# A change to a kernel

A Trainium2 kernel in raw Bass. Each change is traced through the code before it is run; then its result is given, and at the end why.

## The inputs

From the reference program:

~~~python
kernel_name = 'mk_gnn_resnorm_d2_gnn_r8_30dd6c'
~~~

The reference program's inputs, by name, type and shape:

~~~text
x: float32 [6250, 128]
src: int32 [106250]
dst: int32 [106250]
edge_attr_3: float32 [106250, 3]
edge_type_4: int32 [106250]
edge_weight: float32 [106250]
L0_gnn_W_up0: float32 [32, 32]
L0_gnn_W_up1: float32 [32, 32]
L0_gnn_mlp_w0: float32 [8, 64]
L0_gnn_mlp_b0: float32 [64]
L0_gnn_mlp_w1: float32 [64, 64]
L0_gnn_mlp_b1: float32 [64]
L0_gnn_mlp_w2: float32 [64, 128]
L0_gnn_mlp_b2: float32 [128]
L0_gnn_W_out0: float32 [64, 32]
L0_gnn_W_out1: float32 [64, 32]
L1_gnn_W1: float32 [4, 256, 128]
L1_gnn_b1: float32 [4, 128]
L1_gnn_W2: float32 [4, 128, 128]
L1_gnn_b2: float32 [4, 128]
L1_gnn_attn_w: float32 [4, 256]
L1_gnn_attn_b: float32 [4]
L1_gnn_w_ih: float32 [384, 128]
L1_gnn_w_hh: float32 [384, 128]
L1_gnn_b_ih: float32 [384]
L1_gnn_b_hh: float32 [384]
L1_gnn_ln_gamma: float32 [128]
L1_gnn_ln_beta: float32 [128]
~~~

## The kernel

This version passes the check below. Parts that the changes do not touch are left out, as marked.

~~~python
import concourse.bass as bass
from concourse import mybir
from concourse.alu_op_type import AluOpType as ALU
from contextlib import ExitStack
P = 128
N = 6250
E = 106250
H = 128
MUL = 32
NB = 8
T = 4
WIN = 32
TPS = 8
PPS = TPS // 2
SLOTS = 4
STEPS = -(-E // (P * TPS))
TILES = STEPS * TPS
LTILES = TILES + 2 * TPS
NT = -(-N // P)
NP = NT * P
NACC = NP + 16
NACC0 = NP + P
GRP = 7
NG = NT // GRP
PW = H + 1
# ... lines 26 to 28 left out
HALF = P * TPS // 2
# ... lines 30 to 35 left out
def spread(ap, at, n):
    ap = ap.unsqueeze(at)
    shape = list(ap.shape)
    shape[at] = n
    return ap.to_broadcast(shape)
# ... lines 41 to 49 left out
class Mem:
    def __init__(self, nc, ctx):
        self.nc, self.ctx = nc, ctx
    def sb(self, name, shape, dt=f32):
        return self.ctx.enter_context(self.nc.sbuf_tensor(name, shape, dt))
    def ps(self, name, shape, dt=f32):
        return self.ctx.enter_context(self.nc.psum_tensor(name, shape, dt))
# ... lines 57 to 60 left out
def build(nc, a, out):
    top = ExitStack()
    with top:
        m = Mem(nc, top)
        k = dict(
# ... lines 66 to 77 left out
        dram = dict(
            emb=nc.dram_tensor("emb_d", [STEPS + 3, 2 * NB, HALF], f32).ap(),
            node0=nc.dram_tensor("node0_d", [NP, H], f32).ap(),
            p_idx=nc.dram_tensor("p_idx_d", [P, LTILES], u32).ap(),
            q_idx=nc.dram_tensor("q_idx_d", [P, LTILES], u32).ap(),
            key_row=nc.dram_tensor("key_row_d", [STEPS + 2, TPS * P], bf16).ap(),
            x1=nc.dram_tensor("x1_d", [NP, H], f32).ap(),
            x1_t=nc.dram_tensor("x1_t_d", [P, NP], f32).ap(),
            p_tab=nc.dram_tensor("p_tab_d", [NP * T, PW], f32).ap(),
            q_tab=nc.dram_tensor("q_tab_d", [NACC * T, PW], f32).ap(),
        )
        later = update_weights(nc, m)
        with ExitStack() as until_edges1:
            later.update(between_weights(nc, Mem(nc, until_edges1)))
            with ExitStack() as layer0:
                w = layer0_weights(nc, Mem(nc, layer0))
                prepare(nc, a, k, dram, w)
                edges0(nc, a, k, dram, w, later)
                leftover0(nc, a, k, dram, w)
            between(nc, a, k, dram, later)
        k["acc_s"] = m.sb("acc_s", [P, NACC])
        edges1(nc, k, dram)
        leftover1(nc, k, dram)
        update(nc, k, dram, later, out)
def layer0_weights(nc, m):
    return dict(
        w0=m.sb("w0", [2 * NB, P]), b0=m.sb("b0", [P, 1]),
        w1=m.sb("w1", [P, P]), b1=m.sb("b1", [P, 1]),
        w2=m.sb("w2", [P, 2 * P]),
        b2=m.sb("b2", [3, 4 * P], bf16), ones=m.sb("ones", [3, P], bf16),
        y=m.sb("y", [P, TILES, 3]),
        dloc=m.sb("dloc0", [P, LTILES]), left=m.sb("left0", [P, LTILES]),
    )
def between_weights(nc, m):
    return dict(
        out_a=m.sb("out_a", [P, MUL]), out_b=m.sb("out_b", [P, MUL]), att=m.sb("att", [P, 2, T]),
        att_b=m.sb("att_b", [P, T]), w_p=m.sb("w_p", [P, T, PW]), w_q=m.sb("w_q", [P, T, PW]),
        bias_q=m.sb("bias_q", [P, T, PW]),
# ... lines 116 to 122 stand in the diff
def load_later(e, a, w, sem):
    pairs = []
    for c in range(3):
        rows = slice(MUL * c, MUL * (c + 1))
        pairs += [(w["out_a"][rows, :], a["W_out1"][MUL:2 * MUL, :]), (w["out_b"][rows, :], a["W_out1"][0:MUL, :])]
    pairs += [(w["out_a"][3 * MUL:P, :], a["W_out0"][0:MUL, :]), (w["out_b"][3 * MUL:P, :], a["W_out0"][MUL:2 * MUL, :])]
    for part, tab in enumerate((w["w_p"], w["w_q"])):
        rows = slice(H * part, H * (part + 1))
# ... lines 131 to 140 stand in the diff
def split3(e, own, src, hi, mid, lo, rest):
    own.then(e.tensor_copy(hi, src))
    own.then(e.tensor_tensor(rest, src, hi, ALU.subtract))
    own.then(e.tensor_copy(mid, rest))
    own.then(e.tensor_tensor(rest, rest, mid, ALU.subtract))
    own.then(e.tensor_copy(lo, rest))
def prepare(nc, a, k, dram, w):
    with ExitStack() as ctx:
        m = Mem(nc, ctx)
        acc = k["acc"]
# ... lines 151 to 157 left out
        spans = [slice(lo * HALF, hi * HALF) for lo, hi in ((0, SPC // 2), (SPC // 2, SPC))]
# ... lines 159 to 163 left out
        p_idx, q_idx = src_i[:].bitcast(u32), dst_i[:].bitcast(u32)
        n_hit, one = m.sb("n_hit", [P, 2]), m.sb("one", [P, 1])
        norm2 = m.sb("norm2", [P, TILES])
        rows, row = STEPS + 2, TPS * P
        dst_r, type_r = (acc[0:rows, n * row:(n + 1) * row] for n in range(2))
        start_r = acc[0:rows, 2 * row:2 * row + PPS]
        key_r = acc[0:rows, 2 * row + PPS:2 * row + PPS + row // 2].bitcast(bf16)
# ... lines 171 to 175 left out
        x_in = m.sb("x_in", [P, 2, GRP, H])
        x_t = m.sb("x_t", [P, GRP * P])
        tab = m.sb("tab", [P, GRP, H])
        ps_t = m.ps("ps_t", [P, 8, P])
        ps_m = m.ps("ps_m", [P, 8, P])
        ps_n = m.ps("ps_n", [1, 2])
# ... lines 182 to 184 left out
        clear_ok, up_clear, w_clear, gate = (m.sem(n) for n in ("clear_ok", "up_clear", "w_clear", "gate"))
# ... lines 186 to 190 left out
        with nc.Block() as block:
            @block.sync
            def _(e):
                for q in range(ECH):
                    e.dma_start(emb[NB * q:NB * q + NB, :],
                                a["length"][q:q + 1, :].to_broadcast([NB, cols])).then_inc(ld_len, 16)
                e.dma_start(dst_i[:], a["dst"]).then_inc(ld_edge, 16)
                e.dma_start(start_i[:], a["start"].to_broadcast([P, LTILES // 2])).then_inc(ld_edge, 16)
# ... lines 199 to 207 left out
                for half in range(2):
# ... lines 209 to 211 left out
                    e.dma_start(w["w2"][lo:hi, P * half:P * (half + 1)], a["mlp_w2"]).then_inc(ld_w, 16)
                    e.dma_start(w["b0"][lo:hi, :], a["mlp_b0"]).then_inc(ld_w, 16)
                    e.dma_start(w["b1"][lo:hi, :], a["mlp_b1"]).then_inc(ld_w, 16)
                e.dma_start(b2f[:], a["mlp_b2"].to_broadcast([3, P])).then_inc(ld_b2, 16)
# ... lines 216 to 224 left out
                for s in range(3):
                    e.dma_start(dram["emb"][STEPS + s], k["zero"][0:2 * NB, :]).then_inc(stored, 16)
                e.wait_ge(row_ok, 1)
                e.dma_start(dram["key_row"], key_r).then_inc(row_st, 16)
                e.wait_ge(idx_ok, 2)
                e.dma_start(dram["p_idx"], p_idx).then_inc(stored, 16)
                e.dma_start(dram["q_idx"], q_idx).then_inc(stored, 16)
                e.wait_ge(split_ok, 1)
                for r, part in enumerate((b2_hi, b2_mid, b2_lo)):
                    for tile in range(4):
                        e.dma_start(w["b2"][r:r + 1, P * tile:P * (tile + 1)], part[r:r + 1, :])\
# ... lines 236 to 240 left out
            def _(e):
# ... lines 242 to 246 left out
                def node_table(g):
# ... lines 248 to 253 left out
                    e.activation(tab[:], ps_m[:, 0:GRP, :], ACT.Copy, scale=float(MUL) ** -0.5)\
                        .then_inc(tab_ok, 1)
                node_table(0)
                with e.Fori(1, EARLY) as g:
                    node_table(g)
                e.wait_ge(g_own, 3)
                for n, span in enumerate(spans):
                    e.wait_ge(clip_ok, n + 1)
                    e.activation(emb[:, span], emb[:, span], ACT.Square, bias=centre[:], scale=float(NB - 1))\
                        .then_inc(s_own, 1)
                    e.wait_ge(s_own, n + 1)
                    e.activation(emb[:, span], emb[:, span], ACT.Exp, scale=-0.5).then_inc(exp_ok, 1)
                e.wait_ge(norm_ok, 1)
                e.activation(norm2[:], norm2[:], ACT.Sqrt).then_inc(root_ok, 1)
                with e.Fori(EARLY, NG) as g:
                    node_table(g)
            @block.gpsimd
            def _(e):
                own = Own(e, g_own)
                e.memset(w_up[:], 0.0).then_inc(up_clear, 1)
                own.then(e.memset(k["ident"][:], 0.0))
                own.then(e.affine_select(out=k["ident"][:], in_=k["ident"][:], compare_op=ALU.not_equal,
                                         fill=1.0, base=0, pattern=[[-1, P]], channel_multiplier=1))
                own.then(e.iota(centre_i[:], pattern=[[0, 1]], base=0, channel_multiplier=1))
                e.iota(k["part"][:], pattern=[[0, 1]], base=0, channel_multiplier=1,
                       allow_small_or_imprecise_dtypes=True)
                e.iota(k["iota"][:], pattern=[[1, T * P]], base=0, channel_multiplier=0,
                       allow_small_or_imprecise_dtypes=True)
                e.memset(w["w0"][:], 0.0).then_inc(w_clear, 1)
                e.memset(w["w1"][:], 0.0).then_inc(w_clear, 1)
                e.memset(w["w2"][:], 0.0).then_inc(w_clear, 1)
                e.memset(k["zero"][:], 0.0).then_inc(clear_ok, 1)
                x_g = a["x"].rearrange("(t p) f -> p t f", p=P)
                node0_g = dram["node0"].rearrange("(t p) f -> p t f", p=P)
                def load(g, h):
                    e.dma_start(x_in[:, h], x_g[:, bass.ds(g * GRP, GRP), :]).then_inc(ld_x[h], 16)
                def load_again(g, h):
                    e.wait_ge(tr_ok, g - 1)
                    e.sem_inc(gate, 1)
                    load(g, h)
                def store(g):
                    e.wait_ge(tab_ok, g + 1)
                    e.sem_inc(gate, 1)
                    e.dma_start(node0_g[:, bass.ds(g * GRP, GRP), :], tab[:]).then_inc(tab_st, 16)
                for g in range(2):
                    load(g, g)
                with e.Fori(0, (NG - 3) // 2) as i:
# ... lines 301 to 308 left out
            def _(e):
# ... lines 310 to 312 left out
                own.then(e.tensor_scalar(centre[:], centre_i[:], -1.0, None, ALU.mult))
# ... lines 314 to 318 left out
                own.then(e.tensor_tensor(vec2, vec, vec, ALU.mult))
                e.tensor_reduce(norm2[:], vec2, AX.X, ALU.add).then_inc(norm_ok, 1)
# ... lines 321 to 325 left out
                own.then(e.tensor_tensor(dst_r.rearrange(by_pair, q=PPS), dst_r.bitcast(i32).rearrange(by_pair, q=PPS),
                                         spread(start_r.bitcast(i32), 2, 2 * P), ALU.subtract))
                e.scalar_tensor_tensor(key_r, dst_r, float(T), type_r.bitcast(i32), ALU.mult, ALU.add)\
# ... lines 329 to 331 left out
                pairs = "p (g t) -> p g t"
                own.did(e.scalar_tensor_tensor(p_idx, srcf[:], float(T), k["typef"][:], ALU.mult, ALU.add))
# ... lines 334 to 339 left out
                e.sem_inc(idx_ok, 2)
                for n, span in enumerate(spans):
                    e.wait_ge(exp_ok, n + 1)
                    e.scalar_tensor_tensor(emb[:, span], emb[:, span], float(NB) ** 0.5, mask[:, span],
                                           ALU.mult, ALU.mult).then_inc(emb_ok, 1)
# ... lines 345 to 353 left out
                e.sem_inc(hits_ok, 1)
# ... lines 355 to 361 left out
                e.sem_inc(split_ok, 1)
# ... lines 363 to 387 left out
def start_registers(e, tag):
    return [e.alloc_register(f"{tag}_start{p}") for p in range(PPS)]
def run_starts(e, k, j, regs):
    e.load(regs, k["start"][0:1, bass.ds(j * PPS, PPS)])
    return [e.snap(r, min_val=0, max_val=N) for r in regs]
def gather_loop(e, idx, idx_in, table, buf, landed, used, gate):
    slots = len(landed)
    with e.Fori(0, STEPS // slots) as i:
        for h in range(slots):
            e.wait_ge(idx_in[h], i * 16 + 16)
            e.sem_inc(gate, 1)
            e.wait_ge(used, i * slots + (h + 1))
            e.sem_inc(gate, 1)
            for t in range(TPS):
# ... lines 402 to 404 left out
                ).then_inc(landed[h], 16)
# ... lines 406 to 413 left out
        last = e.matmul(ps_w[:, 2 * t:2 * t + 2, :], h2[:, t * P:(t + 1) * P], w["w2"][:], start=False,
                        stop=t % 2 == 1)
# ... lines 416 to 440 left out
def edges0(nc, a, k, dram, w, later):
    with ExitStack() as ctx:
        m = Mem(nc, ctx)
        idx = m.sb("idx0", [P, SLOTS, TPS], u32)
# ... lines 445 to 451 left out
        ps_a = m.ps("ps_a", [P, 2, 4, P])
        idx_in, emb_in, landed = m.sems("idx_in", SLOTS), m.sems("emb_in", 2), m.sems("landed", SLOTS)
        used, gate, h1_mm, h1_ok, h2_mm, h2_ok, w_mm, half_ok, plain_ok, ws_ok, y_ok, own, sum_mm, acc_own = (
            m.sem(n) for n in ("used", "gate0", "h1_mm", "h1_ok", "h2_mm", "h2_ok", "w_mm", "half_ok", "plain_ok",
# ... lines 456 to 458 left out
        with nc.Block() as block:
            @block.sync
            def _(e):
                def load_idx(j, u):
                    e.dma_start(idx[:, u, :], src_v[:, bass.ds(j * TPS, TPS)]).then_inc(idx_in[u], 16)
# ... lines 464 to 472 left out
                with e.Fori(0, STEPS // SLOTS - 1) as i:
                    for u in range(SLOTS):
                        load_emb(i * SLOTS + u, u % 2)
                        e.wait_ge(landed[u], i * (16 * TPS) + 16 * TPS)
# ... lines 477 to 480 left out
                for h in range(2):
                    e.wait_ge(emb_in[h], 16 * (STEPS // 2 + 2 - h))
# ... lines 483 to 486 left out
            def _(e):
                def silu(out, ps, bias, mm, ok, value):
                    e.wait_ge(mm, value)
                    e.activation(out[:], ps[:], ACT.Silu, bias=bias[:]).then_inc(ok, 1)
# ... lines 491 to 507 left out
            def _(e):
# ... lines 509 to 528 left out
                e.sem_inc(acc_own, 2)
                e.sem_inc(plain_ok, 1)
                with e.Fori(0, STEPS // 2) as i:
                    for h in range(2):
                        e.wait_ge(half_ok, i * 2 + (h + 1))
                        e.wait_ge(acc_own, i * 2 + (h + 1))
# ... lines 535 to 541 left out
                        sums(h, 1).then_inc(sum_mm, 1)
            @block.vector
            def _(e):
# ... lines 545 to 549 left out
                def add(j, h):
                    e.load([reg], k["start"][0:1, bass.ds(j * PPS, 1)])
                    at = acc[:, :, bass.ds(e.snap(reg, min_val=0, max_val=N), P)]
                    e.wait_ge(sum_mm, j + 1)
                    e.wait_ge(acc_own, j + 2)
                    e.tensor_tensor(at, at, ps_a[:, h, 0:2, :], ALU.add).then_inc(acc_own, 1)
                def messages(i, u, before):
                    j, h = i * SLOTS + u, u % 2
                    wt, x, mine = tiles_of(ps_w[:, h]), tiles_of(gx[:, u]), msgs[h]
                    s, v, y = x[:, :, 0, :], x[:, :, 1:4, :], w["y"][:, bass.ds(j * TPS, TPS), :]
                    e.wait_ge(landed[u], i * (16 * TPS) + 16 * TPS)
                    e.wait_ge(w_mm, j + 1)
                    mine.ws_product(e, wt, s).then_inc(ws_ok, 1)
                    mine.w0_product(e, wt, s)
                    mine.vy_product(e, v, y).then_inc(own, 1)
                    mine.w2_product(e, wt, v).then_inc(half_ok, 1)
                    e.wait_ge(own, j * 3 + 1)
                    mine.dot_sum(e, 1).then_inc(own, 1)
                    e.wait_ge(half_ok, j + 1)
                    e.sem_inc(used, 1)
# ... lines 570 to 572 left out
                    mine.dot_sum(e, 2).then_inc(own, 1)
                    e.wait_ge(own, j * 3 + 3)
                    mine.w3_product(e, wt).then_inc(plain_ok, 1)
                    one_hot(j + 1, 1 - h)
                e.sem_inc(used, SLOTS)
# ... lines 578 to 584 left out
                e.wait_ge(acc_own, STEPS + 2)
class Turns:
    def __init__(self, turn, gate):
        self.turn, self.gate = turn, gate
    def length(self, plan):
        return sum(x[0] * self.length(x[1]) if isinstance(x[0], int) else 1 for x in plan)
    def emit(self, e, name, plan, done=0, index=()):
        for x in plan:
# ... lines 593 to 598 left out
            else:
                who, work = x
                if who == name:
                    e.wait_ge(self.turn, done + 1)
                    e.sem_inc(self.gate, 1)
                    work(e, index).then_inc(self.turn, 1)
                done = done + 1
def run_if_left(nc, k, m, layer, plan):
    turns = Turns(m.sem("turn"), m.sem("turn_gate"))
    with nc.Block() as block:
        def part(name):
            def run(e):
                flag = e.alloc_register(f"left{layer}_{name}")
                e.load([flag], k["n_left"][0:1, layer:layer + 1])
                with e.If_ne(flag, 0):
                    if name == "sync":
                        e.sem_inc(turns.turn, 1)
# ... lines 616 to 620 left out
def arrived(e, sem, value, turn_nop):
    e.wait_ge(sem, value)
    e.sem_inc(turn_nop, 1)
    return e.nop()
def gather_all(e, idx, table, buf, sem):
    for t in range(TPS):
        e.indirect_dma_start(out=buf[:, t, :], out_offset=None, in_=table,
                             in_offset=bass.IndirectOffsetOnAxis(ap=idx[:, t:t + 1], axis=0)).then_inc(sem, 16)
def leftover0(nc, a, k, dram, w):
    with ExitStack() as ctx:
        m = Mem(nc, ctx)
        idx, emb = m.sb("idx_l", [P, TPS], u32), m.sb("emb_l", [2 * NB, HALF])
# ... lines 633 to 635 left out
        ps_h, ps_w, ps_a = m.ps("ps_hl", [P, HALF]), m.ps("ps_wl", [P, TPS, H]), m.ps("ps_al", [P, 2, P])
# ... lines 637 to 640 left out
        def load(e, index):
            j, = index
            e.dma_start(emb[:], dram["emb"][bass.ds(j, 1)].rearrange("s r n -> (s r) n")).then_inc(in_l, 16)
            e.dma_start(idx[:], src_v[:, bass.ds(j * TPS, TPS)]).then_inc(in_l, 16)
# ... lines 645 to 667 left out
        def add(e, index):
# ... lines 669 to 683 left out
def leftover1(nc, k, dram):
    with ExitStack() as ctx:
        m = Mem(nc, ctx)
        idx, idx_q = m.sb("idx_r", [P, TPS], u32), m.sb("idx_rq", [P, TPS], u32)
        gp, gq = m.sb("gp_r", [P, TPS, PW]), m.sb("gq_r", [P, TPS, PW])
        hid, score = m.sb("hid_r", [P, TPS, H]), m.sb("score_r", [P, TPS])
        sc_t = m.sb("sc_tr", [P, TPS, T])
        hot, hot_n = m.sb("hot_r", [P, TPS, T * P]), m.sb("hot_nr", [P, TPS, P])
        at_key, at_node = m.sb("at_key", [P, TPS]), m.sb("at_node_r", [P, TPS])
        ps_g, ps_s = m.ps("ps_gr", [P, T * P]), m.ps("ps_sr", [T, P])
        in_r, gather_r, nop = m.sem("in_r"), m.sem("gather_r"), m.sem("nop_r")
        def load(e, index):
            j, = index
            cols = bass.ds(j * TPS, TPS)
            e.dma_start(idx[:], dram["p_idx"][:, cols]).then_inc(in_r, 16)
# ... lines 699 to 724 left out
        def add(e, index):
            at = k["acc"][:, bass.ds(index[1] * (T * P), T * P)]
            at_s = k["acc_s"][0:T, bass.ds(index[1] * P, P)]
# ... lines 728 to 738 left out
def between(nc, a, k, dram, later):
    with ExitStack() as ctx:
# ... lines 741 to 752 left out
        w_clear, w_ok, x_ld, x_used, o_mm, sum_ok, var_ok, root_ok, x1_ok, gate = (
# ... lines 754 to 764 left out
        with nc.Block() as block:
            @block.sync
            def _(e):
                pad = (NACC - NP) * T
                e.dma_start(dram["q_tab"][NP * T:NACC * T, :], k["zero"][0:pad, 0:PW]).then_inc(z_st, 16)
                for s in (*p_st, *q_st, x1_st, xt_st):
                    e.sem_inc(s, 16)
                def store_x1(g):
                    e.wait_ge(x1_ok, g + 1)
                    e.dma_start(x1_g[:, bass.ds(g * GRP, GRP), :], x1[:]).then_inc(x1_st, 16)
                def store_x1_t(g):
                    e.wait_ge(t1_ok, g + 1)
                    e.dma_start(dram["x1_t"][:, bass.ds(g * (GRP * P), GRP * P)], x1_t[:]).then_inc(xt_st, 16)
# ... lines 778 to 796 left out
            def _(e):
                e.memset(w_out[:], 0.0).then_inc(w_clear, 1)
                acc = k["acc"][:, 0:2 * NACC0].rearrange("p (b n) -> p b n", b=2)
                e.sem_inc(o_mm, 1)
                e.sem_inc(x_used, 1)
                def load(g):
                    e.wait_ge(x_used, g + 1)
                    e.sem_inc(gate, 1)
                    e.dma_start(x_in[:], x_g[:, bass.ds(g * GRP, GRP), :]).then_inc(x_ld, 16)
                def copy(g):
                    e.wait_ge(o_mm, g + 1)
                    e.tensor_copy(sums[:], acc[:, :, bass.ds(g * (GRP * P), GRP * P)]).then_inc(sums_ok, 1)
# ... lines 809 to 844 left out
            def _(e):
# ... lines 846 to 868 left out
                for s in (p_ok, q_ok):
                    e.sem_inc(s, 1)
# ... lines 871 to 882 left out
            def _(e):
                e.wait_ge(w_clear, 1)
                for c in range(3):
                    rows, vec = slice(MUL * c, MUL * (c + 1)), slice(MUL + c, MUL + c + 3 * (MUL - 1) + 1, 3)
# ... lines 887 to 892 left out
                e.tensor_copy(w_q[:, :, H], att[:, 1, :]).then_inc(w_ok, 1)
# ... lines 894 to 897 left out
                def residual(g):
# ... lines 899 to 901 left out
                    e.scalar_tensor_tensor(x1[:], ps_o[:, 0:GRP, :], 1.0 / ((2 * MUL) ** 0.5 * 16.0), x_in[:],
                                           ALU.mult, ALU.add).then_inc(sum_ok, 1)
                def statistics(g, tiles):
                    if tiles.start == 0:
                        e.wait_ge(sum_ok, g * 4 + 1)
                        e.sem_inc(x_used, 1)
# ... lines 908 to 911 left out
                def variance(g):
                    e.wait_ge(sum_ok, g * 4 + 2)
                    e.sem_inc(gate_v, 1)
# ... lines 915 to 918 left out
                    e.tensor_scalar(rstd[:], mv[:, :, 1], LN_EPS, None, ALU.add).then_inc(var_ok, 1)
# ... lines 920 to 931 left out
                def clear(g):
                    e.wait_ge(sums_ok, g + 1)
                    e.tensor_copy(acc[:, :, bass.ds(g * (GRP * P), GRP * P)], zeros)
                def receiver(g, t):
                    e.wait_ge(q_mm, g * GRP + (t + 1))
                    for n, piece in enumerate(pieces):
                        if t == piece.start:
                            e.wait_ge(q_st[n], g * 16 + 16)
                    e.tensor_tensor(q_buf[:, t, :].rearrange("p (b n) -> p b n", b=2), ps_q[:, :, 0:2 * PW],
                                    bias, ALU.add).then_inc(q_ok, 1)
# ... lines 942 to 944 left out
                with e.Fori(0, NG - 1) as g:
# ... lines 946 to 950 left out
def norm_stats(e, x, stats, mv, rstd, own, at, var_ok, gate):
    for t in range(GRP):
        last = e.bn_stats(stats[:, t, :], x[:, t, :])
    last.then_inc(own, 1)
    e.wait_ge(own, at + 1)
    e.sem_inc(gate, 1)
    for t in range(GRP):
        last = e.bn_aggr(mv[:, t, :], stats[:, t, :])
    last.then_inc(own, 1)
    e.wait_ge(own, at + 2)
    e.tensor_scalar(rstd[:], mv[:, :, 1], LN_EPS, None, ALU.add).then_inc(var_ok, 1)
def norm_apply(e, x, out, mv, rstd, tiles=slice(0, GRP)):
    for t in range(tiles.start, tiles.stop):
        last = e.tensor_scalar(out[:, t, :], x[:, t, :], mv[:, t, 0:1], rstd[:, t:t + 1],
                               ALU.subtract, ALU.mult)
    return last
def edges1(nc, k, dram):
    with ExitStack() as ctx:
        m = Mem(nc, ctx)
        QT = TPS // 2
        idx = m.sb("idx1", [P, SLOTS, TPS], u32)
        gp = m.sb("gp", [P, SLOTS, TPS, PW])
        win = m.sb("win", [P, 2, PPS, PW])
        key_row = m.sb("key_row", [P, 2, TPS * P], bf16)
        hot = m.sb("hot1", [P, 2, TPS, P])
        hot_n = m.sb("hot_n", [P, 2, TPS, WIN])
# ... lines 977 to 1026 stand in the diff
            @block.gpsimd
            def _(e):
# ... lines 1029 to 1046 stand in the diff
                    for t in range(QT * q, QT * (q + 1)):
                        last = e.matmul(ps_e[:, t, 0:PW], hot_x[:, h, t, :], win[:, h, t // 2, :],
                                        start=True, stop=True)
                    last.then_inc(e_mm, 1)
                e.wait_ge(hx_ok, 1)
                e.wait_ge(win_in[0], 16 * PPS)
                for q in range(2):
                    receivers(0, q)
                with e.Fori(0, STEPS // 2) as i:
                    for h in range(2):
                        e.wait_ge(hx_ok, i * 2 + (h + 2))
                        e.wait_ge(win_in[1 - h], i * (16 * PPS) + 16 * PPS * (1 + h))
                        for q in range(2):
                            e.wait_ge(pre_ok, i * 4 + (2 * h + q + 1))
                            receivers(1 - h, q)
                        e.wait_ge(hot_ok, i * 2 + (h + 1))
                        for q in range(2):
                            e.wait_ge(hid_ok, i * 4 + (2 * h + q + 1))
                            for t in range(QT * q, QT * (q + 1)):
# ... lines 1066 to 1074 stand in the diff
                def rows_hot(h, value):
                    e.wait_ge(row_in[h], value)
                    e.tensor_scalar(hot_x[:, h].rearrange("p t n -> p (t n)"), key_row[:, h, :], k["part"][:], None,
                                    ALU.is_equal).then_inc(hx_ok, 1)
                def one_hot(tiles, h):
                    e.tensor_tensor(hot_n[:, h], spread(k["iota"][:, 0:WIN], 1, TPS),
                                    spread(k["dloc"][:, tiles], 2, WIN), ALU.is_equal)
                    e.tensor_tensor(hot_t[:, h], spread(k["iota"][:, 0:T], 1, TPS),
                                    spread(k["typef"][:, tiles], 2, T), ALU.is_equal)
                    e.tensor_tensor(hot[:, h], spread(k["iota"][:, 0:P], 1, TPS),
                                    spread(k["key"][:, tiles], 2, P), ALU.is_equal).then_inc(hot_ok, 1)
                regs = start_registers(e, "sum1")
                def adds(j, h):
                    starts = run_starts(e, k, j, regs)
# ... lines 1089 to 1099 stand in the diff
                    for q in range(2):
                        mine = slice(QT * q, QT * (q + 1))
                        e.wait_ge(e_mm, j * 2 + (q + 1))
                        e.tensor_tensor(hid[:, h, mine, :], ps_e[:, mine, 0:PW], gp[:, u, mine, :],
                                        ALU.add).then_inc(pre_ok, 1)
                    rows_hot(h, i * (16 * SLOTS // 2) + 16 * (u // 2 + 2))
                    e.wait_ge(pre_ok, j * 2 + 2)
                    e.sem_inc(used, 1)
                    if before:
# ... lines 1109 to 1123 stand in the diff
                    for u in range(SLOTS):
                        edge_rows(i, u, True)
                adds(STEPS - 1, 1)
                for s in (acc_own, score_own):
                    e.wait_ge(s, STEPS * PPS + 1)
def update(nc, k, dram, later, out):
    with ExitStack() as ctx:
        m = Mem(nc, ctx)
        half_n = GRP * P // 2
        w2, b2, w_ih, w_hh, b_ih, b_hh, gamma, beta = (later[n] for n in (
            "w2", "b2", "w_ih", "w_hh", "b_ih", "b_hh", "gamma", "beta"))
        b_rz = m.sb("b_rz", [P, 2])
        x1_t, agg_t = m.sb("x1_tu", [P, 2, half_n]), m.sb("agg_t", [P, 2, half_n])
        r, z, cand, diff, both, new_t = (m.sb(n + "_u", [P, 2, half_n]) for n in (
            "r", "z", "cand", "diff", "both", "new_t"))
        x1, x1_beta, new, mid, y = (m.sb(n + "_u", [P, GRP, H]) for n in ("x1", "x1_beta", "new", "mid", "y"))
        stats, mv, rstd = m.sb("stats_u", [P, GRP, 6]), m.sb("mv_u", [P, GRP, 2]), m.sb("rstd_u", [P, GRP])
        ps_a, ps_n = m.ps("ps_au", [P, 2, 512]), m.ps("ps_nu", [P, 8, P])
        ps_r, ps_z, ps_i, ps_h = (m.ps(f"ps_{n}u", [P, 512])[:, 0:half_n] for n in "rzih")
# ... lines 1143 to 1153 left out
        with nc.Block() as block:
            @block.sync
            def _(e):
                e.sem_inc(xt_used, 2)
                e.sem_inc(x_used, 1)
                with e.Fori(0, NG) as g:
                    rows = bass.ds(g * GRP, GRP)
                    e.wait_ge(xt_used, g * 2 + 2)
                    e.dma_start(x1_t[:], dram["x1_t"][:, bass.ds(g * (GRP * P), GRP * P)]
                                .rearrange("p (b n) -> p b n", b=2)).then_inc(xt_ld, 16)
                    e.wait_ge(x_used, g + 1)
                    e.dma_start(x1[:], x1_g[:, rows, :]).then_inc(x_ld, 16)
            @block.gpsimd
            def _(e):
                def both_sum(g, b):
                    e.wait_ge(tanh_ok, g * 2 + (b + 1))
                    e.tensor_tensor(both[:, b, :], x1_t[:, b, :], cand[:, b, :], ALU.add).then_inc(both_ok, 1)
                def beta_sum(g):
                    e.wait_ge(x_ld, g * 16 + 16)
                    e.wait_ge(res_ok, g + 1)
                    e.tensor_tensor(x1_beta[:], x1[:], spread(beta[:], 1, GRP), ALU.add).then_inc(beta_ok, 1)
                    e.wait_ge(beta_ok, g + 1)
                    e.sem_inc(x_used, 1)
# ... lines 1177 to 1179 left out
                def group(g, norm):
# ... lines 1181 to 1186 left out
                    e.sem_inc(xt_used, 1)
# ... lines 1188 to 1191 left out
                def store(g):
                    e.wait_ge(out_ok, g + 2)
                    e.sem_inc(gate_p, 1)
                    e.dma_start(out_g[:, bass.ds(g * GRP, GRP), :], y[:]).then_inc(out_st, 16)
# ... lines 1196 to 1198 left out
                with e.Fori(1, NG) as g:
# ... lines 1200 to 1205 left out
            def _(e):
                def gates(g, b):
                    for out_s, ps, bias, n in ((r, ps_r, b_rz[:, 0:1], 1), (z, ps_z, b_rz[:, 1:2], 2)):
                        e.wait_ge(gate_mm, g * 8 + (b * 4 + n))
                        e.activation(out_s[:, b, :], ps, ACT.Sigmoid, bias=bias).then_inc(rz_ok, 1)
                    e.wait_ge(cand_ok, g * 2 + (b + 2))
                    e.activation(cand[:, b, :], cand[:, b, :], ACT.Tanh, bias=b_ih[:, 2:3]).then_inc(tanh_ok, 1)
                def sums(g, b):
                    e.wait_ge(a_mm, g * 2 + (b + 1))
                    e.activation(agg_t[:, b, :], ps_a[:, b, 0:half_n], ACT.Copy).then_inc(a_ok, 1)
                def nodes(g):
# ... lines 1217 to 1222 left out
                e.preload_act_table(ACT.Sigmoid)
# ... lines 1224 to 1226 left out
                with e.Fori(0, NG - 1) as g:
                    group(g)
                    sums(g + 1, 0)
                    sums(g + 1, 1)
                    nodes(g)
                group(NG - 1)
                nodes(NG - 1)
            @block.tensor
            def _(e):
                acc = k["acc"][:].rearrange("p (n t) -> p t n", t=T)
                def sums(g):
                    for b in range(2):
# ... lines 1239 to 1245 stand in the diff
                    for b in range(2):
                        e.wait_ge(a_ok, g * 2 + (b + 1))
                        for ps, free, value, parts in (
                                (ps_r, rz_ok, g * 4 + (2 * b + 1), ((agg_t, w_ih, 0), (x1_t, w_hh, 0))),
                                (ps_z, rz_ok, g * 4 + (2 * b + 2), ((agg_t, w_ih, 1), (x1_t, w_hh, 1))),
                                (ps_h, mul_ok, g * 2 + (b + 1), ((x1_t, w_hh, 2),)),
                                (ps_i, cand_ok, g * 2 + (b + 1), ((agg_t, w_ih, 2),))):
                            e.wait_ge(free, value)
                            for s, (x, wt, c) in enumerate(parts):
                                last = e.matmul(ps, wt[:, c * H:(c + 1) * H], x[:, b, :], start=s == 0,
# ... lines 1256 to 1265 left out
                e.sem_inc(rz_ok, 2)
                for s in (mul_ok, cand_ok, out_ok, res_ok, new_used):
                    e.sem_inc(s, 1)
# ... lines 1269 to 1272 left out
                with e.Fori(1, NG - 1) as g:
# ... lines 1274 to 1279 left out
            def _(e):
                NORM = 6
                def candidate(g, b):
                    e.wait_ge(rz_ok, g * 4 + (2 * b + 3))
                    e.wait_ge(gate_mm, g * 8 + (4 * b + 3))
                    e.scalar_tensor_tensor(cand[:, b, :], ps_h, b_hh[:, 2:3], r[:, b, :], ALU.add, ALU.mult)\
# ... lines 1286 to 1288 left out
                    e.tensor_tensor(cand[:, b, :], cand[:, b, :], ps_i, ALU.add).then_inc(cand_ok, 1)
                def blend(g, b):
# ... lines 1291 to 1293 left out
                    if b:
                        e.sem_inc(xt_used, 1)
                    e.wait_ge(rz_ok, g * 4 + (2 * b + 4))
                    e.tensor_tensor(diff[:, b, :], diff[:, b, :], z[:, b, :], ALU.mult).then_inc(own_f, 1)
                    e.wait_ge(own_f, g * 4 + (2 * b + 2))
                    e.wait_ge(both_ok, g * 2 + (b + 1))
                    e.tensor_tensor(new_t[:, b, :], both[:, b, :], diff[:, b, :], ALU.add).then_inc(new_t_ok, 1)
# ... lines 1301 to 1303 left out
                def norms(g):
# ... lines 1305 to 1307 left out
                    e.sem_inc(new_used, 1)
                    e.tensor_tensor(mid[:], mid[:], spread(gamma[:], 1, GRP), ALU.mult).then_inc(own_n, 1)
                    e.wait_ge(own_n, g * NORM + 4)
                    e.wait_ge(beta_ok, g + 1)
                    e.tensor_tensor(mid[:], mid[:], x1_beta[:], ALU.add).then_inc(res_ok, 1)
# ... lines 1313 to 1327 left out
                e.tensor_tensor(b_rz[:], b_ih[:, 0:2], b_hh[:, 0:2], ALU.add).then_inc(b_ok, 1)
# ... lines 1329 to 1383 left out
~~~

## The check

Each version is built for the chip and then run in the instruction-level simulator with its race detector on. The run must end, and the outputs must be finite and agree with the reference within bounds. A version can fail by a data race, a semaphore race, a deadlock, NaN or inf, wrong values, a read of memory that it has not written, or a refusal by the build. The simulator fills memory that was never written with NaN and refuses most reads of bytes that still belong to an earlier tile.

## Change 1, to the kernel above

~~~diff
--- before.py
+++ after.py
@@ -116,7 +116,7 @@
     )
 def update_weights(nc, m):
     return dict(
-        w2=m.sb("w2_1", [P, T, H]), b2=m.sb("b2_1", [T, H]), w_ih=m.sb("w_ih", [P, 3 * H]),
+        w2=m.sb("w2_1", [P, T, H]), b2=m.sb("b2_1", [P, H]), w_ih=m.sb("w_ih", [P, 3 * H]),
         w_hh=m.sb("w_hh", [P, 3 * H]), b_ih=m.sb("b_ih", [P, 3]), b_hh=m.sb("b_hh", [P, 3]),
         gamma=m.sb("gamma", [P, H]), beta=m.sb("beta", [P, H]),
     )
@@ -131,10 +131,11 @@
         pairs += [(w["att"][:, part, :], a["attn_wT"][rows, :]),
                   (tab[:, :, 0:H], a["W1"][:, rows, :].rearrange("t i o -> i t o"))]
     pairs += [(w["bias_q"][:, :, 0:H], spread(a["b1"], 0, P)), (w["att_b"][:], a["attn_b"].to_broadcast([P, T])),
-              (w["w2"][:], a["W2"].rearrange("t i o -> i t o")), (w["b2"][:], a["b2"]),
+              (w["w2"][:], a["W2"].rearrange("t i o -> i t o")),
               (w["w_ih"][:], a["w_ihT"]), (w["w_hh"][:], a["w_hhT"]), (w["b_ih"][:], a["b_ihT"]),
               (w["b_hh"][:], a["b_hhT"]), (w["gamma"][:], a["gamma"].to_broadcast([P, H])),
               (w["beta"][:], a["beta"].to_broadcast([P, H]))]
+    pairs += [(w["b2"][WIN * p:WIN * p + T, :], a["b2"]) for p in range(PPS)]
     for to, source in pairs:
         e.dma_start(to, source).then_inc(sem, 16)
     return len(pairs)
@@ -977,50 +978,35 @@
         hot_t = m.sb("hot_t", [P, 2, TPS, T])
         hot_x = m.sb("hot_x", [P, 2, TPS, P])
         hid = m.sb("hid", [P, 2, TPS, PW])
-        score, sc = m.sb("score", [P, 2, TPS]), m.sb("sc", [P, TPS, T])
+        score, sc = m.sb("score", [P, 2, TPS]), m.sb("sc", [P, 2, PPS, WIN])
         ps_e = m.ps("ps_e", [P, TPS, 2 * P])
         ps_g = m.ps("ps_g", [P, 2, PPS, P])
-        ps_s = m.ps("ps_s", [T, 2, PPS, P])
+        ps_s = m.ps("ps_s", [P, 2, PPS, WIN])
         idx_in, landed = m.sems("idx_in1", SLOTS), m.sems("landed1", SLOTS)
         win_in, row_in = m.sems("win_in", 2), m.sems("row_in", 2)
-        (used, gate, hot_ok, hx_ok, e_mm, pre_ok, score_ok, hid_ok, sc_ok, sum_mm, acc_own, score_own) = (
+        (used, gate, hot_ok, hx_ok, e_mm, pre_ok, score_ok, hid_ok, sc_ok, sum_mm, acc_own, score_own, zero_ok) = (
             m.sem(n + "_1") for n in ("used", "gate", "hot_ok", "hx_ok", "e_mm", "pre_ok", "score_ok", "hid_ok",
-                                      "sc_ok", "sum_mm", "acc_own", "score_own"))
+                                      "sc_ok", "sum_mm", "acc_own", "score_own", "zero_ok"))
         with nc.Block() as block:
+            def load_windows(e, regs, j, h):
+                for p, start in enumerate(run_starts(e, k, j, regs)):
+                    e.dma_start(win[:, h, p, :], dram["q_tab"][bass.ds(start * T, P), :]).then_inc(win_in[h], 16)
+            def load_row(e, j, h):
+                e.dma_start(key_row[:, h, :], dram["key_row"][bass.ds(j, 1), :].to_broadcast([P, TPS * P]))\
+                    .then_inc(row_in[h], 16)
+            def load_idx(e, j, u):
+                e.dma_start(idx[:, u, :], dram["p_idx"][:, bass.ds(j * TPS, TPS)]).then_inc(idx_in[u], 16)
             @block.sync
             def _(e):
                 regs = start_registers(e, "window")
-                def load_windows(j, h):
-                    for p, start in enumerate(run_starts(e, k, j, regs)):
-                        e.dma_start(win[:, h, p, :], dram["q_tab"][bass.ds(start * T, P), :]).then_inc(win_in[h], 16)
-                def load_row(j, h):
-                    e.dma_start(key_row[:, h, :], dram["key_row"][bass.ds(j, 1), :].to_broadcast([P, TPS * P]))\
-                        .then_inc(row_in[h], 16)
-                def load_idx(j, u):
-                    e.dma_start(idx[:, u, :], dram["p_idx"][:, bass.ds(j * TPS, TPS)]).then_inc(idx_in[u], 16)
                 for u in range(SLOTS):
-                    load_idx(u, u)
+                    load_idx(e, u, u)
                 for h in range(2):
-                    load_row(h, h)
-                    load_windows(h, h)
+                    load_row(e, h, h)
+                    load_windows(e, regs, h, h)
                 for h in range(2):
                     e.wait_ge(hx_ok, h + 1)
-                    load_row(h + 2, h)
-                with e.Fori(0, STEPS // SLOTS - 1) as i:
-                    for u in range(SLOTS):
-                        h = u % 2
-                        e.wait_ge(e_mm, i * (2 * SLOTS) + (2 * u + 2))
-                        load_windows(i * SLOTS + (u + 2), h)
-                        e.wait_ge(hx_ok, i * SLOTS + (u + 3))
-                        load_row(i * SLOTS + (u + 4), h)
-                        e.wait_ge(landed[u], i * (16 * TPS) + 16 * TPS)
-                        load_idx(i * SLOTS + (u + SLOTS), u)
-                for j in range(STEPS - SLOTS, STEPS):
-                    e.wait_ge(e_mm, 2 * j + 2)
-                    load_windows(j + 2, j % 2)
-                    if j + 4 < STEPS + 2:
-                        e.wait_ge(hx_ok, j + 3)
-                        load_row(j + 4, j % 2)
+                    load_row(e, h + 2, h)
                 for h in range(2):
                     e.wait_ge(win_in[h], 16 * PPS * (STEPS // 2 + 1))
                     e.wait_ge(row_in[h], 16 * (STEPS // 2 + 1))
@@ -1029,18 +1015,35 @@
                 gather_loop(e, idx, idx_in, dram["p_tab"], gp, landed, used, gate)
             @block.scalar
             def _(e):
+                regs = start_registers(e, "window_a")
+                def rows(j, h):
+                    for q in range(2):
+                        e.wait_ge(pre_ok, j * 2 + (q + 1))
+                        mine = slice(QT * q, QT * (q + 1))
+                        e.activation(score[:, h, mine], hid[:, h, mine, H], ACT.Sigmoid).then_inc(score_ok, 1)
+                        e.wait_ge(score_ok, j * 2 + (q + 1))
+                        for t in range(QT * q, QT * (q + 1)):
+                            last = e.activation(hid[:, h, t, 0:H], hid[:, h, t, 0:H], ACT.Relu,
+                                                scale=score[:, h, t:t + 1])
+                        last.then_inc(hid_ok, 1)
                 e.preload_act_table(ACT.Sigmoid)
-                with e.Fori(0, STEPS // 2) as i:
-                    for h in range(2):
-                        for q in range(2):
-                            e.wait_ge(pre_ok, i * 4 + (2 * h + q + 1))
-                            mine = slice(QT * q, QT * (q + 1))
-                            e.activation(score[:, h, mine], hid[:, h, mine, H], ACT.Sigmoid).then_inc(score_ok, 1)
-                            e.wait_ge(score_ok, i * 4 + (2 * h + q + 1))
-                            for t in range(QT * q, QT * (q + 1)):
-                                last = e.activation(hid[:, h, t, 0:H], hid[:, h, t, 0:H], ACT.Relu,
-                                                    scale=score[:, h, t:t + 1])
-                            last.then_inc(hid_ok, 1)
+                with e.Fori(0, STEPS // SLOTS - 1) as i:
+                    for u in range(SLOTS):
+                        h = u % 2
+                        rows(i * SLOTS + u, h)
+                        e.wait_ge(e_mm, i * (2 * SLOTS) + (2 * u + 2))
+                        load_windows(e, regs, i * SLOTS + (u + 2), h)
+                        e.wait_ge(hx_ok, i * SLOTS + (u + 3))
+                        load_row(e, i * SLOTS + (u + 4), h)
+                        e.wait_ge(landed[u], i * (16 * TPS) + 16 * TPS)
+                        load_idx(e, i * SLOTS + (u + SLOTS), u)
+                for j in range(STEPS - SLOTS, STEPS):
+                    rows(j, j % 2)
+                    e.wait_ge(e_mm, 2 * j + 2)
+                    load_windows(e, regs, j + 2, j % 2)
+                    if j + 4 < STEPS + 2:
+                        e.wait_ge(hx_ok, j + 3)
+                        load_row(e, j + 4, j % 2)
             @block.tensor
             def _(e):
                 def receivers(h, q):
@@ -1066,9 +1069,9 @@
                                 e.matmul(ps_g[:, h, t // 2, :], hid[:, h, t, 0:H], hot[:, h, t, :],
                                          start=t % 2 == 0, stop=t % 2 == 1)
                         e.wait_ge(sc_ok, i * 2 + (h + 1))
-                        for t in range(TPS):
-                            last = e.matmul(ps_s[:, h, t // 2, 0:WIN], sc[:, t, :], hot_n[:, h, t, :],
-                                            start=t % 2 == 0, stop=t % 2 == 1)
+                        for n in range(2):
+                            last = e.matmul(ps_s[:, h], sc[:, n].rearrange("p g w -> p (g w)"), hot_n[:, h, n::2, :],
+                                            start=n == 0, stop=n == 1)
                         last.then_inc(sum_mm, 1)
             @block.vector
             def _(e):
@@ -1089,11 +1092,12 @@
                     e.wait_ge(sum_mm, j + 1)
                     for p in range(PPS):
                         at = k["acc"][:, bass.ds(starts[p] * T, P)]
-                        at_s = k["acc_s"][0:T, bass.ds(starts[p], WIN)]
+                        mine = slice(WIN * p, WIN * p + T)
+                        at_s = k["acc_s"][mine, bass.ds(starts[p], WIN)]
                         e.wait_ge(acc_own, j * PPS + (p + 1))
                         e.tensor_tensor(at, at, ps_g[:, h, p, :], ALU.add).then_inc(acc_own, 1)
                         e.wait_ge(score_own, j * PPS + (p + 1))
-                        e.tensor_tensor(at_s, at_s, ps_s[:, h, p, 0:WIN], ALU.add).then_inc(score_own, 1)
+                        e.tensor_tensor(at_s, at_s, ps_s[mine, h, p, :], ALU.add).then_inc(score_own, 1)
                 def edge_rows(i, u, before):
                     j, h = i * SLOTS + u, u % 2
                     e.wait_ge(landed[u], i * (16 * TPS) + 16 * TPS)
@@ -1109,15 +1113,20 @@
                         adds(j - 1, 1 - h)
                     e.wait_ge(score_ok, j * 2 + 2)
                     e.wait_ge(hot_ok, j + 1)
-                    e.tensor_tensor(sc[:], hot_t[:, h], spread(score[:, h, :], 2, T), ALU.mult).then_inc(sc_ok, 1)
+                    for n in range(2):
+                        last = e.tensor_tensor(sc[:, n, :, 0:T], hot_t[:, h, n::2, :],
+                                               spread(score[:, h, n::2], 2, T), ALU.mult)
+                    last.then_inc(sc_ok, 1)
                     one_hot(bass.ds(j * TPS + TPS, TPS), 1 - h)
-                e.memset(k["acc_s"][0:T, :], 0.0)
                 e.sem_inc(used, SLOTS)
-                for s in (acc_own, score_own):
-                    e.sem_inc(s, 1)
                 for h in range(2):
                     rows_hot(h, 16)
                 one_hot(slice(0, TPS), 0)
+                e.memset(sc[:], 0.0).then_inc(zero_ok, 1)
+                e.memset(k["acc_s"][:], 0.0).then_inc(zero_ok, 1)
+                e.wait_ge(zero_ok, 2)
+                for s in (acc_own, score_own):
+                    e.sem_inc(s, 1)
                 for u in range(SLOTS):
                     edge_rows(0, u, u > 0)
                 with e.Fori(1, STEPS // SLOTS) as i:
@@ -1239,7 +1248,7 @@
                         nodes = bass.ds(g * (GRP * P) + b * half_n, half_n)
                         for t in range(T):
                             e.matmul(ps_a[:, b, 0:half_n], w2[:, t, :], acc[:, t, nodes], start=t == 0, stop=False)
-                        e.matmul(ps_a[:, b, 0:half_n], b2[:], k["acc_s"][0:T, nodes], start=False, stop=True)\
+                        e.matmul(ps_a[:, b, 0:half_n], b2[:], k["acc_s"][:, nodes], start=False, stop=True)\
                             .then_inc(a_mm, 1)
                 def gates(g):
                     e.wait_ge(xt_ld, g * 16 + 16)
~~~

### Trace

1. Hunk by hunk.
   - `update_weights`: `b2_1` goes from `[T, H]` to `[P, H]`, that is 4 to 128 partitions of 512 bytes.
   - `load_later`: the single load of `w["b2"][:]` goes, and four loads of `w["b2"][WIN * p:WIN * p + T, :]` arrive.
   - `edges1` allocations: `sc` becomes `[P, 2, PPS, WIN]`, `ps_s` becomes `[P, 2, PPS, WIN]`, and semaphore `zero_ok` is new.
   - Sync and scalar: the steady loads of windows, rows and indices move to the scalar queue, mixed with `rows(j, h)`. Sync keeps the prologue and final waits.
   - Tensor: eight score matmuls become two, with 128-row output.
   - Vector: `adds` uses partitions `32p..32p+3` of `acc_s` and `ps_s`. `sc` is written by two strided ops. The memsets of `sc` and `acc_s` are tied to `zero_ok`.
   - `update`: the last `ps_a` matmul contracts over `b2[:]` and `k["acc_s"][:, nodes]`, all 128 partitions.

2. Space. `b2` already took 512 bytes per partition. `sc` grows from 128 to 1024 bytes, which is small, and the total cannot be formed from the printed lines. In PSUM, `ps_e` holds 8 KiB of data, `ps_g` 4 KiB and `ps_s` 1 KiB, less than before.

3. Which rows of `b2` are written? With `WIN = 32`, `T = 4`, `PPS = 4`, the loads cover rows 0-3, 32-35, 64-67 and 96-99. That is 16 of 128. Rows 4-31, 36-63, 68-95 and 100-127 get nothing from `load_later`. The count of DMAs follows through `return len(pairs)`, so whoever waits on it has a consistent number. Does any other printed line write `b2`? The visible memsets cover `w_up`, `ident`, `w["w0"]`, `w["w1"]`, `w["w2"]` of layer 0, `k["zero"]`, `w_out`, `sc` and `acc_s`. None names `later["b2"]`. The `w["b2"]` of `layer0_weights` is another tensor, `[3, 4 * P]`. Left-out lines are not visible. This stays open until its reader is traced.

4. Score matmul shapes. `sc[:, n]` flattens to `[128, 128]`, and `hot_n[:, h, n::2, :]` is `[128, 4, 32]`, 128 columns. The output `ps_s[:, h]` is `[128, 4, 32]`, 512 bytes in one bank. Row `32p + t`, column block `p` is the product for pair `p`, which is what `ps_s[mine, h, p, :]` reads. Tiles `n::2` are 0,2,4,6 and 1,3,5,7, so `start=n == 0` and `stop=n == 1` accumulate the two tiles of each pair. Off-diagonal blocks are finite and never read. Operands in `adds` both start at partition `32p`, so they share a quadrant.

5. Do the two halves of `ps_s` now collide? Both lie within 1 KiB, so they share one bank, where formerly each half took 2 KiB. The Trainium skill's PSUM page makes a TensorE write against a VectorE read of one bank and quadrant an error even at disjoint columns. At step j, `adds(j - 1, 1 - h)` reads after `sum_mm` reaches j. The PE's step-j write waits `sc_ok` of j+1, and that increment is on the `sc` op issued after those adds on the strictly FIFO VectorE. For j = 1: adds(0) reads after `sum_mm` 1, and the PE writes after `sc_ok` 2. For j = 103 (`STEPS` is 104) the final `adds` follows the last matmul. The `start` flag clears bits of the whole bank, but the other half's group is already stopped and its data stays. Closed by `last.then_inc(sc_ok, 1)`.

6. `sc` padding and reuse. Columns T..31 are zeroed once by `e.memset(sc[:], 0.0)`, with `e.wait_ge(zero_ok, 2)` before the first `edge_rows`. Rewriting `sc` at step j comes after `e.wait_ge(sum_mm, j + 1)` called with j-1, so the PE has finished with it. `acc_s` is zeroed on all 128 partitions, which leaves rows outside the groups at 0. `acc_own` and `score_own` receive their 1 before the first `adds`, and their totals remain 417.

7. Can scalar deadlock? At step j it does `rows` (needs `pre_ok` 2j+2), then waits `e_mm` 2j+2, already implied by that. It then waits `hx_ok` j+3, raised by `rows_hot` in `edge_rows(j)`, which needs row j+2. For j = 0, row 2 comes from sync; for j = 2, row 4 was issued by scalar at step 0. That vector op precedes `adds` and the `score_ok` wait, so it does not hang on scalar. The PE at step j needs window j+1: from sync at j = 0, from scalar's step j-1 later. At j = 50 that is window 51, issued at step 49. At j = 102 and 103 windows 104 and 105 are issued and no row, since `j + 4 < 106` is false. `landed[u]` of step j depends on gathers, whose indices come from sync for the first four steps and from scalar's step j-4 later. No cycle.

8. Semaphores fed by two queues. `row_in[0]` gets rows 0 and 2 from sync, then row 4 from scalar after `hx_ok` 3, which follows the wait for 32. `win_in[0]` gets window 2 only after `e_mm` 2, following the wait for 64. Sync's final waits match 53 loads per half. No wait can be met by the wrong increment.

9. Back to `b2` at its reader: `e.matmul(ps_a[:, b, 0:half_n], b2[:], k["acc_s"][:, nodes], start=False, stop=True)`. The contraction now takes all 128 rows of `b2`. `acc_s` holds 0 on rows 4-31 and the like, but 0 times NaN is NaN. `b2_1` is allocated on the outermost `Mem` before the layer scopes and stays alive, so its unwritten rows hold the simulator's NaN fill and no earlier scope's bytes. For g = 0, b = 0, every element of `ps_a` sums 112 such products. `agg_t` copies it, the gates use it, and it reaches `out`. This occurs on every schedule.

10. Weighing. The zero half of the scheme is only on `acc_s`; nothing printed clears the other 112 rows of `b2`. The queue move and the shared bank hold up. The cause is a never-written read, but since such bytes are filled with NaN and are not refused, it should appear as a NaN from the `ps_a` matmul. The forecast is a failure by NaN, with a report of an unwritten read the nearest alternative.

Verdict before the run: it produces NaN or inf (chance of passing: 4 in 100).

### Result

The version read memory that it had not written, or went out of bounds.

~~~text
RuntimeError: Attempt to read data for sbuf tensor b2_1 (id: 18) accessed memory that's partially uninitialized
~~~

## Trying a fix

Step 9 found it: `b2_1` in the message is the update's `b2`, partially uninitialized because `load_later` fills 16 of 128 rows. The repair must supply finite values for the other 112; writing them in `load_later` keeps them within the counted DMAs, over rows disjoint from the existing loads.

~~~diff
--- before.py
+++ after.py
@@ -137,4 +137,5 @@
               (w["beta"][:], a["beta"].to_broadcast([P, H]))]
     pairs += [(w["b2"][WIN * p:WIN * p + T, :], a["b2"]) for p in range(PPS)]
+    pairs += [(w["b2"][WIN * p + T:WIN * (p + 1), :], a["b2"][0:1, :].to_broadcast([WIN - T, H])) for p in range(PPS)]
     for to, source in pairs:
         e.dma_start(to, source).then_inc(sem, 16)
~~~

Four broadcasts of 28 rows add the missing 112, and no destinations overlap. The filler meets rows of `acc_s` that the memset leaves at zero, so it contributes exact zeros to `ps_a`. `return len(pairs)` grows by four; a left-out wait likely uses it. The remaining risks are that hidden count and a race the early stop concealed. The failed run already reached the update, so a pass is likely. Chance of passing: 87 in 100.

The patched version passed the check.

The pass confirms that the message came from the 112 rows. It does not compare the filler copies with zeros. The wait that uses the count is in left-out lines, so the pass shows only that the four added loads led to no reported race, hang or unwritten read. The patch cures the fault and adds no order between engines. It costs four more loads, and the padding cancels only while those rows of `acc_s` stay zero. The patched version was not run on a chip.

## Why change 1 failed

The deciding rule comes from the message: most reads of partly unwritten bytes are refused, this one even though `acc_s` holds zeros on those rows. The message does not name the instruction; the printed reader that takes every row is the last `ps_a` matmul. Before the change, `b2` was `[T, H]` and `(w["b2"][:], a["b2"])` filled it whole.

Chip harm is unclear and not run. `acc_s` is zero on the padding rows, so finite leftovers would vanish, while NaN or infinity would spoil `ps_a`.

The trace in hindsight. The cause was right, but the predicted symptom was not. Steps 3 and 9 decided it.

Step 9 is false in letting the value travel: "`agg_t` copies it, the gates use it, and it reaches `out`". The run ends with the error at a read of `b2_1`. Step 10 is false in "such bytes are filled with NaN and are not refused": the message is a refusal.

Step 3 left open whether unprinted lines write the rest of `b2`; the result settles that doubt. The patched version, which keeps the queue move and the shared `ps_s` bank, passed, so the simulator does not object to what steps 5, 7 and 8 allow.

To carry over. When an operand is widened to all partitions so that zero rows cancel, check that every row of both matmul operands is written before the read. A zero in one operand does not excuse unwritten rows in the other, and this simulator stops at the read.
